# A change to a kernel

A Trainium2 kernel in Tile for eight cores. Each change is traced through the code before it is run; then its result is given, and at the end why.

## The reference

~~~python
import numpy as np
import jax
import jax.numpy as jnp
def _softmax(x, axis=-1):
    return jax.nn.softmax(x, axis=axis)
def _gelu(x):
    return jax.nn.gelu(x, approximate=True)
def _silu(x):
    return jax.nn.silu(x)
def _sigmoid(x):
    return jax.nn.sigmoid(x)
def _layernorm(x, axis=-1, eps=1e-5):
    m = jnp.mean(x, axis=axis, keepdims=True)
    v = jnp.var(x, axis=axis, keepdims=True)
    return (x - m) / jnp.sqrt(v + eps)
def _scatter_add(tgt, idx, src, axis=0):
    return tgt.at[idx].add(src)
def _segment_sum(src, seg, n):
    return jax.ops.segment_sum(src, seg, n)
kernel_name = 'mk_rec_standalone_d1_rec_0c4865'
def setup_float32(seed: int = 0):
    np.random.seed(seed)
    _w = jnp.asarray
    def _rec_inputs():
        import jax
        import jax.numpy as jnp
        _rk = jax.random.key(0)
        r_inputs = -0.000292821 + 1.00034 * jax.random.normal(jax.random.fold_in(_rk, 1), (4096, 32, 64), jnp.float32)
        return r_inputs
    r_inputs = _rec_inputs()
    def _L0_rec_setup():
        import jax, jax.numpy as jnp
        import numpy as np
        F = 32
        def _pair_indices(f):
            i_idx, j_idx = np.triu_indices(f, k=1)
            return (jnp.asarray(i_idx), jnp.asarray(j_idx))
        key = jax.random.key(0)
        k1, k2 = jax.random.split(key)
        B, D = (2048, 64)
        P = F * (F - 1) // 2
        inputs = jax.random.normal(k1, (B, F, D), dtype=jnp.float32)
        W = jax.random.normal(k2, (P, D, D), dtype=jnp.float32) * (1.0 / np.sqrt(D))
        return {'inputs': inputs, 'W': W}
    _L0_rec_all = _L0_rec_setup()
    _L0_rec_in = {k: v for k, v in _L0_rec_all.items() if k in ('W', )}
    del _L0_rec_all
    return {
        "r_inputs": r_inputs,
        "L0_rec_W": _L0_rec_in["W"],
    }
def reference_float32(r_inputs, L0_rec_W):
    import jax
    import jax.numpy as jnp
    def _L0_rec_ref(inputs, W):
        import jax, jax.numpy as jnp
        import numpy as np
        F = 32
        def _pair_indices(f):
            i_idx, j_idx = np.triu_indices(f, k=1)
            return (jnp.asarray(i_idx), jnp.asarray(j_idx))
        i_idx, j_idx = _pair_indices(F)
        vi = inputs[:, i_idx, :]
        vj = inputs[:, j_idx, :]
        vdotw = jnp.einsum('bpd,pde->bpe', vi, W)
        inter = vdotw * vj
        B = inputs.shape[0]
        return inter.reshape(B, -1)
    y = _L0_rec_ref(r_inputs, L0_rec_W)
    return y
def setup_inputs():
    return {k: jnp.asarray(v).astype(jnp.bfloat16) for k, v in setup_float32(0).items()}
def reference(**inputs):
    out = reference_float32(**{k: v.astype(jnp.float32) for k, v in inputs.items()})
    return jax.tree.map(lambda v: v.astype(jnp.bfloat16), out)
~~~

## The kernel

This version passes the check below.

~~~python
from concourse import bass, mybir, masks
from concourse.libnrt import ArmIdentity
from concourse.kernels.custom_comms.operand import get_peer_info
GROUPS = [list(range(8))]
F, D, B = 32, 64, 4096
NT = 4
P_PAIRS = F * (F - 1) // 2
NCH = 8
CU = P_PAIRS // NCH
CC = CU * D
PW = 16
CUTS = [0, 8, 31, CU]
X_FROM = {5: 1, 2: 2, 3: 3}
def input_shard_spec():
    return {}
def off(i):
    return i * (2 * F - i - 1) // 2
def segments(p0, p1):
    res = []
    for i in range(F - 1):
        a, b = max(p0, off(i)), min(p1, off(i + 1))
        if a < b:
            res.append((i, a - off(i), b - off(i)))
    return res
def w_layout():
    lay, widths = [], []
    for c in range(NCH):
        at, pos = [0, 0], {}
        for i, j0, j1 in segments(c * CU, (c + 1) * CU):
            pos[i] = at[i % 2] - j0 * D
            at[i % 2] += (j1 - j0) * D
        lay.append(pos)
        widths.append(at)
    return lay, widths
def kernel(tc, ins, outs):
    nc = tc.nc
    bf = mybir.dt.bfloat16
    f32 = mybir.dt.float32
    POOL = mybir.EngineType.Pool
    x, w, out = ins["r_inputs"], ins["L0_rec_W"], outs[0]
    xf = x.rearrange("b f d -> b (f d)")
    lay, widths = w_layout()
    phys = {a.logical: a.pa for a in (ArmIdentity(k, n=128) for k in range(128))}
    NSUB = len(CUTS) - 1
    with (
        tc.tile_pool(name="const", bufs=1) as cpool,
        tc.tile_pool(name="xt", bufs=2) as xtpool,
        tc.tile_pool(name="stg", bufs=3) as spool,
        tc.tile_pool(name="ps", bufs=4, space=bass.MemoryType.PSUM) as ppool,
    ):
        ident = cpool.tile([128, 128], bf, name="ident")
        W = [cpool.tile([128, max(widths[c])], bf, name=f"W{c}") for c in range(NCH)]
        xts = [cpool.tile([128, F * D], bf, name=f"x{t}") for t in range(NT)]
        xh = cpool.tile([128, F * D], bf, name="xh")
        slots = cpool.tile([128, 7, CC], bf, name="slots")
        shared = [slots[:]] + [W[c][:] for c in range(1, NCH)] + [xts[t][:] for t in range(1, NT)]
        def load_w(c, p0, p1, cond=None):
            res = []
            for i, j0, j1 in segments(p0, p1):
                h = (i % 2) * D
                b = lay[c][i]
                kw = {} if cond is None else {"cond": cond}
                res.append(nc.scalar.dma_start(
                    out=W[c][h:h + D, b + j0 * D:b + j1 * D].rearrange("d (p e) -> d p e", e=D),
                    in_=w[off(i) + j0:off(i) + j1].rearrange("p d e -> d p e"), **kw))
            return res
        with tc.collective(replica_groups=GROUPS, shared_outs=shared, sems=8 + 1 + NSUB + (NCH - 1) + (NT - 1)) as cc:
            arr = [None] + list(cc.sems[0:7])
            credit, local = cc.sems[7], cc.sems[8]
            sub_sem = list(cc.sems[9:9 + NSUB])
            w_sem = [None] + list(cc.sems[9 + NSUB:9 + NSUB + NCH - 1])
            x_sem = [None] + list(cc.sems[9 + NSUB + NCH - 1:])
            masks.make_identity(nc, ident[:])
            XA = (CUTS[1] + 1) * D
            for arm in tc.SwitchCoreId([mybir.EngineType.SP], n=128):
                row = (arm.logical % 8) * NT * 128
                nc.sync.dma_start(out=xts[0][:, 0:XA], in_=xf[row:row + 128, 0:XA])
                nc.sync.dma_start(out=xts[0][:, XA:F * D], in_=xf[row:row + 128, XA:F * D])
            pid = nc.sync.partition_id()
            load_w(0, CUTS[0], CUTS[1])
            load_w(0, CUTS[1], CUTS[2])
            pid_a = nc.scalar.partition_id()
            load_w(0, CUTS[2], CUTS[3], cond=(pid_a == 0))
            def transposes(t, xT, c0, c1, copy):
                for g in range(c0, c1, 8):
                    n = min(8, c1 - g)
                    pt = ppool.tile([128, 1024], bf, name="pt", tag="ps")
                    for q in range(n):
                        c = g + q
                        nc.tensor.transpose(pt[:, q * 128:(q + 1) * 128], xts[t][:, c * 128:(c + 1) * 128], ident[:])
                    copy(xT[:, g * 128:(g + n) * 128], pt[:, 0:n * 128])
            def compute(t, c, p0, p1, xT, stg):
                last = None
                for (i, j0, j1) in segments(p0, p1):
                    h = (i % 2) * D
                    for u0 in range(j0, j1, PW):
                        u1 = min(j1, u0 + PW)
                        n = (u1 - u0) * D
                        b = lay[c][i] + u0 * D
                        ps = ppool.tile([128, PW * D], f32, name="ps", tag="ps")
                        for s in range(0, n, 512):
                            e = min(n, s + 512)
                            nc.tensor.matmul(ps[:, s:e], lhsT=xT[h:h + D, (i // 2) * 128:(i // 2 + 1) * 128],
                                             rhs=W[c][h:h + D, b + s:b + e], start=True, stop=True)
                        o = (off(i) + u0 - c * CU) * D
                        xo = (i + 1 + u0) * D
                        last = nc.vector.tensor_mul(stg[:, o:o + n], ps[:, 0:n], xts[t][:, xo:xo + n])
                return last
            def send(peer, dst, src, sem):
                cc.remote_dma(dst, src, remote_sem=sem, pid=peer.peer_pid, routing_id=peer.peer_routing_id,
                              dma_engine_mask=peer.peer_dma_mask, local_sem=local)
                cc.wait_inc(local, peer.peer_dma_mask.bit_count(), acquire_for_writing=[src], block_collective=True)
            def core_arms():
                for arm in tc.SwitchCoreId([POOL], n=128):
                    r = arm.logical % 8
                    chip = arm.logical - r
                    peers = [get_peer_info(arm.pa, phys[chip + q]) for q in range(8)]
                    back = [get_peer_info(phys[chip + q], arm.pa).peer_dma_mask.bit_count() for q in range(8)]
                    yield r, peers, back
            def store(src, row, c0, c1):
                nc.sync.dma_start(out=out[row:row + 128, c0:c1], in_=src, cond=(pid == 0))
            def aux(k, r, peers, back):
                for c in range(1, NCH):
                    if max(c - 2, 0) != k:
                        continue
                    halves = [W[c][h * D:(h + 1) * D, 0:widths[c][h]] for h in range(2)]
                    if r == 0:
                        cc.wait_inc(w_sem[c], 2 * back[c], acquire=halves)
                    elif r == c:
                        for a in halves:
                            send(peers[0], a, a, w_sem[c])
                if k == 3:
                    for q, t in X_FROM.items():
                        if r == 0:
                            cc.wait_inc(x_sem[t], back[q], acquire=[xts[t][:]])
                        elif r == q:
                            send(peers[0], xts[t][:], xh[:], x_sem[t])
            for t in range(NT):
                xT = xtpool.tile([128, 16 * 128], bf, name="xT")
                if t == 0:
                    transposes(t, xT, 0, 1, nc.vector.tensor_copy)
                else:
                    transposes(t, xT, 0, 16, nc.scalar.copy)
                for c in range(NCH):
                    k = t * NCH + c
                    stg = spool.tile([128, CC], bf, name="stg")
                    if k == 0:
                        for s in range(NSUB):
                            a, b = CUTS[s] * D, CUTS[s + 1] * D
                            last = compute(t, c, CUTS[s], CUTS[s + 1], xT, stg)
                            if s == 1:
                                transposes(t, xT, 1, 16, nc.scalar.copy)
                                load_w(0, CUTS[2], CUTS[3], cond=(pid_a != 0))
                                load_w(1, CU, 2 * CU, cond=(pid_a != 0))
                            if s == 2:
                                first = True
                                for c2 in range(2, NCH):
                                    for ld in load_w(c2, c2 * CU, (c2 + 1) * CU, cond=(pid_a != 0)):
                                        if first:
                                            tc.add_manual_dep(ld.ins, last.ins.name, mybir.DependencyInfo(
                                                mybir.DependencyClass.Sync, mybir.DependencyReason.DATA), reason="order")
                                        first = False
                                for t2 in range(1, NT):
                                    nc.scalar.dma_start(out=xts[t2][:], in_=xf[bass.ds(pid_a * (NT * 128) + t2 * 128, 128), :],
                                                        cond=(pid_a != 0))
                                nc.scalar.dma_start(out=xh[:], in_=xf[bass.ds((pid_a % NT) * 128, 128), :], cond=(pid_a > 1))
                            for r, peers, back in core_arms():
                                if r == 0:
                                    if s == 0:
                                        cc.wait_inc(sub_sem[0], sum(back[1:4]), acquire=[slots[:, 0:3, a:b]])
                                        cc.wait_inc(sub_sem[1], sum(back[4:8]), acquire=[slots[:, 3:7, a:b]])
                                    elif s == 1:
                                        cc.wait_inc(sub_sem[2], sum(back[1:]), acquire=[slots[:, :, a:b]])
                                    else:
                                        for q in range(1, 8):
                                            cc.wait_inc(arr[q], back[q], acquire=[slots[:, q - 1, a:b]])
                                else:
                                    sem = [sub_sem[0 if r < 4 else 1], sub_sem[2], arr[r]][s]
                                    send(peers[0], slots[:, r - 1, a:b], stg[:, a:b], sem)
                                if s == NSUB - 1:
                                    aux(k, r, peers, back)
                        rows = out.rearrange("(r t p) c -> p r t c", r=8, p=128)
                        a, b = CUTS[0] * D, CUTS[1] * D
                        store(stg[:, a:b], 0, a, b)
                        nc.sync.dma_start(out=rows[:, 1:4, 0, a:b], in_=slots[:, 0:3, a:b], cond=(pid == 0))
                        a2, b2 = CUTS[1] * D, CUTS[2] * D
                        store(stg[:, a2:b2], 0, a2, b2)
                        nc.sync.dma_start(out=rows[:, 4:8, 0, a:b], in_=slots[:, 3:7, a:b], cond=(pid == 0))
                        nc.sync.dma_start(out=rows[:, 1:8, 0, a2:b2], in_=slots[:, :, a2:b2], cond=(pid == 0))
                        a, b = CUTS[2] * D, CUTS[3] * D
                        store(stg[:, a:b], 0, a, b)
                        for q in range(1, 8):
                            store(slots[:, q - 1, a:b], q * NT * 128, a, b)
                        continue
                    compute(t, c, c * CU, (c + 1) * CU, xT, stg)
                    for r, peers, back in core_arms():
                        if r == 0:
                            for q in range(1, 8):
                                m = peers[q].peer_dma_mask
                                cc.remote_sem_update(credit, pid=peers[q].peer_pid, routing_id=peers[q].peer_routing_id,
                                                     dma_engine_mask=m & -m, release=[slots[:, q - 1, :]], local_sem=local)
                            cc.wait_inc(local, 7, block_collective=True)
                            for q in range(1, 8):
                                cc.wait_inc(arr[q], back[q], acquire=[slots[:, q - 1, :]])
                        else:
                            cc.wait_inc(credit, 1, block_collective=True)
                            send(peers[0], slots[:, r - 1, :], stg[:], arr[r])
                        aux(k, r, peers, back)
                    store(stg[:], t * 128, c * CC, (c + 1) * CC)
                    for q in range(1, 8):
                        store(slots[:, q - 1, :], q * NT * 128 + t * 128, c * CC, (c + 1) * CC)
~~~

## The check

Each version is built for the chip and then run in the instruction-level simulator with its race detector on. The run must end, and the outputs must be finite and agree with the reference within bounds. A version can fail by a data race, a semaphore race, a deadlock, NaN or inf, wrong values, a read of memory that it has not written, or a refusal by the build. The simulator fills memory that was never written with NaN and refuses most reads of bytes that still belong to an earlier tile. Tile gives a tile its slot at its first write; tiles of one tag take their slots in the order in which the code first writes them, while other ready work may be reordered; a deadlock over slots is found when the kernel is built.

## Change 1, to the kernel above

~~~diff
--- before.py
+++ after.py
@@ -5,12 +5,13 @@
 F, D, B = 32, 64, 4096
 NT = 4
 P_PAIRS = F * (F - 1) // 2
-NCH = 8
+NCH = 16
 CU = P_PAIRS // NCH
 CC = CU * D
 PW = 16
-CUTS = [0, 8, 31, CU]
-X_FROM = {5: 1, 2: 2, 3: 3}
+CUTS = [0, 8, 16, CU]
+HELPER = 1
+X_ROUND = {4: 1, 10: 2, 16: 3}
 def input_shard_spec():
     return {}
 def off(i):
@@ -41,19 +42,18 @@
     xf = x.rearrange("b f d -> b (f d)")
     lay, widths = w_layout()
     phys = {a.logical: a.pa for a in (ArmIdentity(k, n=128) for k in range(128))}
-    NSUB = len(CUTS) - 1
     with (
         tc.tile_pool(name="const", bufs=1) as cpool,
         tc.tile_pool(name="xt", bufs=2) as xtpool,
-        tc.tile_pool(name="stg", bufs=3) as spool,
+        tc.tile_pool(name="stg", bufs=5) as spool,
         tc.tile_pool(name="ps", bufs=4, space=bass.MemoryType.PSUM) as ppool,
     ):
         ident = cpool.tile([128, 128], bf, name="ident")
         W = [cpool.tile([128, max(widths[c])], bf, name=f"W{c}") for c in range(NCH)]
         xts = [cpool.tile([128, F * D], bf, name=f"x{t}") for t in range(NT)]
         xh = cpool.tile([128, F * D], bf, name="xh")
-        slots = cpool.tile([128, 7, CC], bf, name="slots")
-        shared = [slots[:]] + [W[c][:] for c in range(1, NCH)] + [xts[t][:] for t in range(1, NT)]
+        slots = cpool.tile([128, 7, 2, CC], bf, name="slots")
+        shared = [slots[:]] + [W[c][:] for c in range(2, NCH)] + [xts[t][:] for t in range(1, NT)]
         def load_w(c, p0, p1, cond=None):
             res = []
             for i, j0, j1 in segments(p0, p1):
@@ -64,23 +64,20 @@
                     out=W[c][h:h + D, b + j0 * D:b + j1 * D].rearrange("d (p e) -> d p e", e=D),
                     in_=w[off(i) + j0:off(i) + j1].rearrange("p d e -> d p e"), **kw))
             return res
-        with tc.collective(replica_groups=GROUPS, shared_outs=shared, sems=8 + 1 + NSUB + (NCH - 1) + (NT - 1)) as cc:
+        with tc.collective(replica_groups=GROUPS, shared_outs=shared, sems=11) as cc:
             arr = [None] + list(cc.sems[0:7])
-            credit, local = cc.sems[7], cc.sems[8]
-            sub_sem = list(cc.sems[9:9 + NSUB])
-            w_sem = [None] + list(cc.sems[9 + NSUB:9 + NSUB + NCH - 1])
-            x_sem = [None] + list(cc.sems[9 + NSUB + NCH - 1:])
+            credit, local, w_sem, x_sem = cc.sems[7:11]
             masks.make_identity(nc, ident[:])
-            XA = (CUTS[1] + 1) * D
+            xcut = [0] + [(p + 1) * D for p in CUTS[1:-1]] + [F * D]
             for arm in tc.SwitchCoreId([mybir.EngineType.SP], n=128):
                 row = (arm.logical % 8) * NT * 128
-                nc.sync.dma_start(out=xts[0][:, 0:XA], in_=xf[row:row + 128, 0:XA])
-                nc.sync.dma_start(out=xts[0][:, XA:F * D], in_=xf[row:row + 128, XA:F * D])
+                for a, b in zip(xcut, xcut[1:]):
+                    nc.sync.dma_start(out=xts[0][:, a:b], in_=xf[row:row + 128, a:b])
             pid = nc.sync.partition_id()
-            load_w(0, CUTS[0], CUTS[1])
-            load_w(0, CUTS[1], CUTS[2])
+            for a, b in zip(CUTS, CUTS[1:]):
+                load_w(0, a, b)
+            load_w(1, CU, 2 * CU)
             pid_a = nc.scalar.partition_id()
-            load_w(0, CUTS[2], CUTS[3], cond=(pid_a == 0))
             def transposes(t, xT, c0, c1, copy):
                 for g in range(c0, c1, 8):
                     n = min(8, c1 - g)
@@ -117,95 +114,97 @@
                     peers = [get_peer_info(arm.pa, phys[chip + q]) for q in range(8)]
                     back = [get_peer_info(phys[chip + q], arm.pa).peer_dma_mask.bit_count() for q in range(8)]
                     yield r, peers, back
-            def store(src, row, c0, c1):
-                nc.sync.dma_start(out=out[row:row + 128, c0:c1], in_=src, cond=(pid == 0))
+            def exchange(k, stg, a, b, r, peers, back):
+                if r == 0:
+                    for q in range(1, 8):
+                        cc.wait_inc(arr[q], back[q], acquire=[slots[:, q - 1, k % 2, a:b]])
+                else:
+                    send(peers[0], slots[:, r - 1, k % 2, a:b], stg[:, a:b], arr[r])
             def aux(k, r, peers, back):
-                for c in range(1, NCH):
-                    if max(c - 2, 0) != k:
-                        continue
-                    halves = [W[c][h * D:(h + 1) * D, 0:widths[c][h]] for h in range(2)]
+                if 2 <= k < NCH:
+                    halves = [W[k][h * D:(h + 1) * D, 0:widths[k][h]] for h in range(2) if widths[k][h]]
                     if r == 0:
-                        cc.wait_inc(w_sem[c], 2 * back[c], acquire=halves)
-                    elif r == c:
+                        cc.wait_inc(w_sem, len(halves) * back[HELPER], acquire=halves)
+                    elif r == HELPER:
                         for a in halves:
-                            send(peers[0], a, a, w_sem[c])
-                if k == 3:
-                    for q, t in X_FROM.items():
-                        if r == 0:
-                            cc.wait_inc(x_sem[t], back[q], acquire=[xts[t][:]])
-                        elif r == q:
-                            send(peers[0], xts[t][:], xh[:], x_sem[t])
-            for t in range(NT):
-                xT = xtpool.tile([128, 16 * 128], bf, name="xT")
-                if t == 0:
-                    transposes(t, xT, 0, 1, nc.vector.tensor_copy)
-                else:
+                            send(peers[0], a, a, w_sem)
+                if k in X_ROUND:
+                    t = X_ROUND[k]
+                    if r == 0:
+                        cc.wait_inc(x_sem, back[HELPER], acquire=[xts[t][:]])
+                    elif r == HELPER:
+                        send(peers[0], xts[t][:], xh[:], x_sem)
+            rows = out.rearrange("(r t p) c -> p r t c", r=8, p=128)
+            def store(q0, q1, t, k, a, b, step=1):
+                c = k % NCH * CC
+                src = stgs[k][:, a:b] if q0 == 0 else slots[:, q0 - 1:q1 - 1:step, k % 2, a:b]
+                dst = rows[:, 0, t, c + a:c + b] if q0 == 0 else rows[:, q0:q1:step, t, c + a:c + b]
+                nc.sync.dma_start(out=dst, in_=src, cond=(pid == 0))
+            stgs = {}
+            lasts = {}
+            def fetch(k):
+                loads = []
+                if k < NCH:
+                    loads += load_w(k, k * CU, (k + 1) * CU, cond=(pid_a != 0))
+                if k + 2 in X_ROUND:
+                    t = X_ROUND[k + 2]
+                    loads.append(nc.scalar.dma_start(
+                        out=xts[t][:], in_=xf[bass.ds(pid_a * (NT * 128) + t * 128, 128), :], cond=(pid_a != 0)))
+                    loads.append(nc.scalar.dma_start(
+                        out=xh[:], in_=xf[t * 128:(t + 1) * 128, :], cond=(pid_a == HELPER)))
+                if loads and k - 2 in lasts:
+                    tc.add_manual_dep(loads[0].ins, lasts[k - 2].ins.name, mybir.DependencyInfo(
+                        mybir.DependencyClass.Sync, mybir.DependencyReason.DATA), reason="order")
+            xT = xtpool.tile([128, 16 * 128], bf, name="xT")
+            A, B1, E = CUTS[1] * D, CUTS[2] * D, CC
+            stgs[0] = spool.tile([128, CC], bf, name="stg")
+            stgs[1] = spool.tile([128, CC], bf, name="stg")
+            transposes(0, xT, 0, 1, nc.vector.tensor_copy)
+            compute(0, 0, 0, CUTS[1], xT, stgs[0])
+            transposes(0, xT, 1, 2, nc.scalar.copy)
+            for r, peers, back in core_arms():
+                exchange(0, stgs[0], 0, A, r, peers, back)
+            compute(0, 0, CUTS[1], CUTS[2], xT, stgs[0])
+            lasts[0] = compute(0, 0, CUTS[2], CUTS[3], xT, stgs[0])
+            for r, peers, back in core_arms():
+                exchange(0, stgs[0], A, E, r, peers, back)
+            fetch(2)
+            lasts[1] = compute(0, 1, CU, 2 * CU, xT, stgs[1])
+            for r, peers, back in core_arms():
+                exchange(1, stgs[1], 0, E, r, peers, back)
+            transposes(0, xT, 2, 16, nc.scalar.copy)
+            store(0, 1, 0, 0, 0, A)
+            store(0, 1, 0, 0, A, B1)
+            store(1, 2, 0, 0, 0, A)
+            store(2, 8, 0, 0, 0, A, 2)
+            store(0, 1, 0, 0, B1, E)
+            store(1, 2, 0, 0, A, E)
+            store(3, 8, 0, 0, 0, A, 2)
+            store(0, 1, 0, 1, 0, E)
+            store(2, 3, 0, 0, A, E)
+            store(1, 2, 0, 1, 0, E)
+            for q in (4, 6, 3, 5, 7):
+                store(q, q + 1, 0, 0, A, E)
+            for q in range(2, 8):
+                store(q, q + 1, 0, 1, 0, E)
+            for k in range(2, NT * NCH):
+                t, c = divmod(k, NCH)
+                if c == 0:
+                    xT = xtpool.tile([128, 16 * 128], bf, name="xT")
                     transposes(t, xT, 0, 16, nc.scalar.copy)
-                for c in range(NCH):
-                    k = t * NCH + c
-                    stg = spool.tile([128, CC], bf, name="stg")
-                    if k == 0:
-                        for s in range(NSUB):
-                            a, b = CUTS[s] * D, CUTS[s + 1] * D
-                            last = compute(t, c, CUTS[s], CUTS[s + 1], xT, stg)
-                            if s == 1:
-                                transposes(t, xT, 1, 16, nc.scalar.copy)
-                                load_w(0, CUTS[2], CUTS[3], cond=(pid_a != 0))
-                                load_w(1, CU, 2 * CU, cond=(pid_a != 0))
-                            if s == 2:
-                                first = True
-                                for c2 in range(2, NCH):
-                                    for ld in load_w(c2, c2 * CU, (c2 + 1) * CU, cond=(pid_a != 0)):
-                                        if first:
-                                            tc.add_manual_dep(ld.ins, last.ins.name, mybir.DependencyInfo(
-                                                mybir.DependencyClass.Sync, mybir.DependencyReason.DATA), reason="order")
-                                        first = False
-                                for t2 in range(1, NT):
-                                    nc.scalar.dma_start(out=xts[t2][:], in_=xf[bass.ds(pid_a * (NT * 128) + t2 * 128, 128), :],
-                                                        cond=(pid_a != 0))
-                                nc.scalar.dma_start(out=xh[:], in_=xf[bass.ds((pid_a % NT) * 128, 128), :], cond=(pid_a > 1))
-                            for r, peers, back in core_arms():
-                                if r == 0:
-                                    if s == 0:
-                                        cc.wait_inc(sub_sem[0], sum(back[1:4]), acquire=[slots[:, 0:3, a:b]])
-                                        cc.wait_inc(sub_sem[1], sum(back[4:8]), acquire=[slots[:, 3:7, a:b]])
-                                    elif s == 1:
-                                        cc.wait_inc(sub_sem[2], sum(back[1:]), acquire=[slots[:, :, a:b]])
-                                    else:
-                                        for q in range(1, 8):
-                                            cc.wait_inc(arr[q], back[q], acquire=[slots[:, q - 1, a:b]])
-                                else:
-                                    sem = [sub_sem[0 if r < 4 else 1], sub_sem[2], arr[r]][s]
-                                    send(peers[0], slots[:, r - 1, a:b], stg[:, a:b], sem)
-                                if s == NSUB - 1:
-                                    aux(k, r, peers, back)
-                        rows = out.rearrange("(r t p) c -> p r t c", r=8, p=128)
-                        a, b = CUTS[0] * D, CUTS[1] * D
-                        store(stg[:, a:b], 0, a, b)
-                        nc.sync.dma_start(out=rows[:, 1:4, 0, a:b], in_=slots[:, 0:3, a:b], cond=(pid == 0))
-                        a2, b2 = CUTS[1] * D, CUTS[2] * D
-                        store(stg[:, a2:b2], 0, a2, b2)
-                        nc.sync.dma_start(out=rows[:, 4:8, 0, a:b], in_=slots[:, 3:7, a:b], cond=(pid == 0))
-                        nc.sync.dma_start(out=rows[:, 1:8, 0, a2:b2], in_=slots[:, :, a2:b2], cond=(pid == 0))
-                        a, b = CUTS[2] * D, CUTS[3] * D
-                        store(stg[:, a:b], 0, a, b)
+                stgs[k] = spool.tile([128, CC], bf, name="stg")
+                fetch(k + 1)
+                lasts[k] = compute(t, c, c * CU, (c + 1) * CU, xT, stgs[k])
+                for r, peers, back in core_arms():
+                    if r == 0:
                         for q in range(1, 8):
-                            store(slots[:, q - 1, a:b], q * NT * 128, a, b)
-                        continue
-                    compute(t, c, c * CU, (c + 1) * CU, xT, stg)
-                    for r, peers, back in core_arms():
-                        if r == 0:
-                            for q in range(1, 8):
-                                m = peers[q].peer_dma_mask
-                                cc.remote_sem_update(credit, pid=peers[q].peer_pid, routing_id=peers[q].peer_routing_id,
-                                                     dma_engine_mask=m & -m, release=[slots[:, q - 1, :]], local_sem=local)
-                            cc.wait_inc(local, 7, block_collective=True)
-                            for q in range(1, 8):
-                                cc.wait_inc(arr[q], back[q], acquire=[slots[:, q - 1, :]])
-                        else:
-                            cc.wait_inc(credit, 1, block_collective=True)
-                            send(peers[0], slots[:, r - 1, :], stg[:], arr[r])
-                        aux(k, r, peers, back)
-                    store(stg[:], t * 128, c * CC, (c + 1) * CC)
-                    for q in range(1, 8):
-                        store(slots[:, q - 1, :], q * NT * 128 + t * 128, c * CC, (c + 1) * CC)
+                            m = peers[q].peer_dma_mask
+                            cc.remote_sem_update(credit, pid=peers[q].peer_pid, routing_id=peers[q].peer_routing_id,
+                                                 dma_engine_mask=m & -m, release=[slots[:, q - 1, k % 2, :]], local_sem=local)
+                        cc.wait_inc(local, 7, block_collective=True)
+                    else:
+                        cc.wait_inc(credit, 1, block_collective=True)
+                    exchange(k, stgs[k], 0, E, r, peers, back)
+                    aux(k, r, peers, back)
+                for q in range(8):
+                    store(q, q + 1, t, k, 0, E)
~~~

### Trace

1. The diff, hunk by hunk.
 - Constants: `NCH = 16`, so `CU` is 31 and `CC` is 1984. `CUTS = [0, 8, 16, CU]`; `HELPER = 1`; `X_ROUND = {4: 1, 10: 2, 16: 3}`.
 - Pools: stg `bufs=5`. `slots` becomes `[128, 7, 2, CC]`. `shared` drops W1.
 - Semaphores: 11, with one `w_sem` and one `x_sem`.
 - Initial loads: x0 in three pieces, W0 and W1 on every core without a condition.
 - `exchange`, `aux`, `store`, `fetch`: slots indexed by `k % 2`, W[k] and xts sent to core 0 by core 1, prefetch of W[k+1] with `cond=(pid_a != 0)`.
 - Rounds 0 and 1 are unrolled without credit; rounds 2 to 63 are a loop with credit.

2. Space. `slots` is 7·2·1984·2 = 55552 bytes, the same as 7·3968·2 before. The 16 W tiles take at most 16·3968 = 63488 bytes, stg 5·3968 = 19840, xts 16384, xh 4096, xT 8192 and ident 256. The sum is about 167808 bytes, against the roughly 208 KiB usable that the Trainium skill's page on SBUF gives. The ps tag is 4096 bytes, two banks, times 4 buffers: eight banks. It fits.

3. Is x0 there before its first reads? `xcut` is [0, 576, 1088, 2048]. Pairs 0 to 7 are i = 0 with x columns 64 to 576, inside piece one; pairs 8 to 15 end at 1088, and pairs 16 to 30 at 2048. `transposes(0, xT, 0, 1, ...)` gives features 0 and 1. Chunk 1 is pairs 31 to 61: i = 1 with 30 pairs and i = 2 with one. Feature 2 comes from `transposes(0, xT, 1, 2, ...)`, written before chunk 1. Groups 2 to 15 follow before round 2. All covered.

4. Can early increments on `arr[q]` meet the wrong wait? Core q sends 0:A, A:E and round 1 to the same semaphore with no credit. Each `send` ends in `cc.wait_inc(local, ...)`, and the Trainium skill's DMA page states that a semaphore increment is a strongly ordered write landing after earlier writes of that engine. If the remote increment precedes the local one, each group has fully landed before the next begins, so the first count can only come from the first group. How the collective emits the two increments is not printed; nothing printed shows a mix. This is a small residual doubt only.

5. Credit from round 2 on. Core 0 sends credit k, waits local 7, then waits `arr[q]` from all seven cores. A peer waits for credit before its send, so credit k+1 cannot leave before credit k was consumed. `release=[slots[:, q - 1, k % 2, :]]` ties it to the stores of round k-2 from the same half: round 2 reuses half 0 after round 0's stores, round 63 half 1 after round 61's. Peers can therefore not overwrite a half still being stored.

6. Store coverage in rounds 0 and 1. Own columns: 0:A, A:B1, B1:E. Columns 0:A of the others: q = 1, then `slots[:, 1:7:2]` for 2, 4, 6, then `slots[:, 2:7:2]` for 3, 5, 7. Columns A:E: 1, 2, then 4, 6, 3, 5, 7. Round 1: 0, 1, then 2 to 7. Every cell is written once.

7. Who writes xts[1..3] on core 0? `X_ROUND` delivers x1 in round 4, x2 in round 10 and x3 in round 16. They are first read in rounds 16, 32 and 48. The helper fills `xh` in `fetch(2)`, `fetch(8)` and `fetch(14)`, each before the send and, in code order, after the previous send of xh. In time.

8. Who writes W[k] on core 0 before its first read? `load_w(0, ...)` and `load_w(1, ...)` have no condition, so chunks 0 and 1 are present. For 2 to 15 the only local load is in `fetch`: `load_w(k, k * CU, (k + 1) * CU, cond=(pid_a != 0))`, which is skipped on core 0. The only other writer is the helper's `send(peers[0], a, a, w_sem)`, received by `cc.wait_inc(w_sem, len(halves) * back[HELPER], acquire=halves)` under `if 2 <= k < NCH` with `halves` from `W[k]`.

9. When does that run relative to the read? In the loop, `lasts[k] = compute(t, c, c * CU, (c + 1) * CU, xT, stgs[k])` comes first and `aux(k, r, peers, back)` after it, at the end of the same round. For k = 2, c = 2: compute reads `W[2][h:h + D, ...]` on all cores including core 0, with i = 2 and i = 3. `aux(2)` acquires W[2] only afterwards. The removed code used `max(c - 2, 0) != k`, so W2 came in round 0 and W3 in round 1, ahead of their use. The new index removes that lead.

10. Could an ordering elsewhere rescue it? Dependencies follow code order, so the acquire is a write after compute's reads; it can be held behind them, never put before them. Nothing makes core 0's matmuls of round 2 wait for `w_sem`. Could the helper's data still land in time by luck? The helper sends W2 only after it has sent round 0, round 1, received credit 2 and sent round 2, each send with a wait on `local`. Core 0's PE needs only PSUM slots and two or three multiplies after chunk 1. The reads come well ahead of the data.

11. What do those matmuls read? W[2] in pool const, bufs 1, has no earlier tile beneath it and no executed write on core 0, so the bytes are the NaN fill. The products land in ps with `start=True`, pass through `nc.vector.tensor_mul` into core 0's stg, and `store(0, 1, 0, 2, 0, E)` writes rows 0 to 127. The middle trip k = 9 and the last, k = 15, repeat this. Round 18 onwards finds W2 present.

12. The same place also holds a race: the helper's write into core 0's W[2] is not ordered after core 0's matmul reads, because credit 2 releases only `slots`. It shows only when the late remote write arrives, after the reads have already taken the fill.

13. Weighing. Space, semaphore counts, credit and stores close. The certain fault is core 0 multiplying by W[2] before any write reached it, giving NaN in its round 2 product; the unordered remote write comes second. The forecast is a failure with NaN, with an unwritten-memory report or the race as the nearest alternatives.

Verdict before the run: it produces NaN or inf (chance of passing: 4 in 100).

### Result

The version read memory that it had not written, or went out of bounds.

~~~text
concourse.bass_interp.WorkerFailure: Worker process crashed during simulation: 1 (exit code 1)
Worker 1 raised RuntimeError: Attempt to read data for sbuf tensor W2_109 (id: 9) accessed memory that's uninitialized
~~~

## Trying a fix

Steps 8 to 11 found this fault: `W2_109` is `W[2]`, which core 0 multiplies by in round 2 before `aux(2)` acquires it. The message refuses the read instead of yielding NaN. Its 1 numbers a worker; nothing printed ties that to a core.

~~~diff
--- before.py
+++ after.py
@@ -122,6 +122,6 @@
                     send(peers[0], slots[:, r - 1, k % 2, a:b], stg[:, a:b], arr[r])
             def aux(k, r, peers, back):
-                if 2 <= k < NCH:
-                    halves = [W[k][h * D:(h + 1) * D, 0:widths[k][h]] for h in range(2) if widths[k][h]]
+                if 2 <= k + 1 < NCH:
+                    halves = [W[k + 1][h * D:(h + 1) * D, 0:widths[k + 1][h]] for h in range(2) if widths[k + 1][h]]
                     if r == 0:
                         cc.wait_inc(w_sem, len(halves) * back[HELPER], acquire=halves)
@@ -173,4 +173,5 @@
             for r, peers, back in core_arms():
                 exchange(1, stgs[1], 0, E, r, peers, back)
+                aux(1, r, peers, back)
             transposes(0, xT, 2, 16, nc.scalar.copy)
             store(0, 1, 0, 0, 0, A)
~~~

Each of W[2] to W[15] is now acquired one round before its first read, and `fetch(k + 1)` still precedes the helper's send. Space and announced totals stay the same. The remaining risk is a semaphore race the crash hid: `arr`, `credit` and `w_sem` each carry successive groups whose order rests on the sender's `local` wait. That tempers an otherwise good chance. Chance of passing: 66 in 100.

The patched version failed with a semaphore race.

~~~text
concourse.bass_interp.WorkerRaceCondition: Worker process crashed during simulation: 1 (exit code 1)
Worker 1 raised bass_rust.SemaphoreRace: SP (I-111559) waits for semaphore $101 collective_0_88 >= 16, which can be met by core 1 (I-558) (incremented it to 16) and also by core 1 (I-1255) (incremented it to 48): on hardware the wait may pass after either.
~~~

### A second try, on top of the first

The first fault is gone; it had hidden this one. On core 0, SP waits for 16 on what is likely `arr[1]` before storing slot columns 0:A. Core 1 sends 0:A, A:E and round 1, without credit, likely making 16, 32 and 48. `local` lets core 1 issue the next send, but does not order its remote increment after the counted increments or core 0's wait. Step 4's doubt was the fault: the change merged separate semaphores. Later, credit k+1 waits only for the stores of round k-1, so neighbouring rounds on `arr` and `credit` overlap too. Alternating semaphores restore order through that release; 0:A needs its own `head`. Nothing releases neighbouring deliveries on `w_sem`, or those on `x_sem`, against their earlier waits, so here each delivery gets its own semaphore, as before the change.

~~~diff
--- before.py
+++ after.py
@@ -65,7 +65,10 @@
                     in_=w[off(i) + j0:off(i) + j1].rearrange("p d e -> d p e"), **kw))
             return res
-        with tc.collective(replica_groups=GROUPS, shared_outs=shared, sems=11) as cc:
-            arr = [None] + list(cc.sems[0:7])
-            credit, local, w_sem, x_sem = cc.sems[7:11]
+        with tc.collective(replica_groups=GROUPS, shared_outs=shared, sems=18 + (NCH - 2) + (NT - 1)) as cc:
+            arr = [[None] + list(cc.sems[0:7]), [None] + list(cc.sems[7:14])]
+            credit = list(cc.sems[14:16])
+            local, head = cc.sems[16], cc.sems[17]
+            w_sem = [None, None] + list(cc.sems[18:16 + NCH])
+            x_sem = [None] + list(cc.sems[16 + NCH:])
             masks.make_identity(nc, ident[:])
             xcut = [0] + [(p + 1) * D for p in CUTS[1:-1]] + [F * D]
@@ -118,21 +121,21 @@
                 if r == 0:
                     for q in range(1, 8):
-                        cc.wait_inc(arr[q], back[q], acquire=[slots[:, q - 1, k % 2, a:b]])
+                        cc.wait_inc(arr[k % 2][q], back[q], acquire=[slots[:, q - 1, k % 2, a:b]])
                 else:
-                    send(peers[0], slots[:, r - 1, k % 2, a:b], stg[:, a:b], arr[r])
+                    send(peers[0], slots[:, r - 1, k % 2, a:b], stg[:, a:b], arr[k % 2][r])
             def aux(k, r, peers, back):
                 if 2 <= k + 1 < NCH:
                     halves = [W[k + 1][h * D:(h + 1) * D, 0:widths[k + 1][h]] for h in range(2) if widths[k + 1][h]]
                     if r == 0:
-                        cc.wait_inc(w_sem, len(halves) * back[HELPER], acquire=halves)
+                        cc.wait_inc(w_sem[k + 1], len(halves) * back[HELPER], acquire=halves)
                     elif r == HELPER:
                         for a in halves:
-                            send(peers[0], a, a, w_sem)
+                            send(peers[0], a, a, w_sem[k + 1])
                 if k in X_ROUND:
                     t = X_ROUND[k]
                     if r == 0:
-                        cc.wait_inc(x_sem, back[HELPER], acquire=[xts[t][:]])
+                        cc.wait_inc(x_sem[t], back[HELPER], acquire=[xts[t][:]])
                     elif r == HELPER:
-                        send(peers[0], xts[t][:], xh[:], x_sem)
+                        send(peers[0], xts[t][:], xh[:], x_sem[t])
             rows = out.rearrange("(r t p) c -> p r t c", r=8, p=128)
             def store(q0, q1, t, k, a, b, step=1):
@@ -164,5 +167,8 @@
             transposes(0, xT, 1, 2, nc.scalar.copy)
             for r, peers, back in core_arms():
-                exchange(0, stgs[0], 0, A, r, peers, back)
+                if r == 0:
+                    cc.wait_inc(head, sum(back[1:]), acquire=[slots[:, :, 0, 0:A]])
+                else:
+                    send(peers[0], slots[:, r - 1, 0, 0:A], stgs[0][:, 0:A], head)
             compute(0, 0, CUTS[1], CUTS[2], xT, stgs[0])
             lasts[0] = compute(0, 0, CUTS[2], CUTS[3], xT, stgs[0])
@@ -201,9 +207,9 @@
                         for q in range(1, 8):
                             m = peers[q].peer_dma_mask
-                            cc.remote_sem_update(credit, pid=peers[q].peer_pid, routing_id=peers[q].peer_routing_id,
+                            cc.remote_sem_update(credit[k % 2], pid=peers[q].peer_pid, routing_id=peers[q].peer_routing_id,
                                                  dma_engine_mask=m & -m, release=[slots[:, q - 1, k % 2, :]], local_sem=local)
                         cc.wait_inc(local, 7, block_collective=True)
                     else:
-                        cc.wait_inc(credit, 1, block_collective=True)
+                        cc.wait_inc(credit[k % 2], 1, block_collective=True)
                     exchange(k, stgs[k], 0, E, r, peers, back)
                     aux(k, r, peers, back)
~~~

Two uses of one `arr` or `credit` semaphore are now two rounds apart, and the release of that half orders the later after the earlier wait. `head`, each `w_sem` and each `x_sem` serve one announced total. The new cost is 35 collective semaphores against 22 in the passing kernel; a limit on them, or a data race still hidden, is the remaining risk. Space is unchanged, so passing is likelier than not. Chance of passing: 77 in 100.

The patched version passed the check.

The pass confirms that the two patches together remove the refused read and the reported semaphore race; the patched version was not run on a chip. They cure both faults. The second message concerned one wait only, so the splits of `credit`, `w_sem` and `x_sem` are not proven singly, and one `w_sem` per chunk may be more than needed. `head` gives up an overlap: any peer's 0:A store waits for all seven.

## Why change 1 failed

Two rules, both from the collective's semantics, decide the case. By default `cc.wait_inc` only declares a coming count; of this core's accesses to the buffers in `acquire=`, only the later ones wait for it. An acquire written after the matmuls therefore cannot hold them. Before the change, `max(c - 2, 0) != k` delivered W2 in round 0 and W3 in round 1.

For a wait for at least a count, another core's increment outside that count is safe only if it is ordered after the wait or after the increments counted. Before the change, the three groups of round 0 used `sub_sem[0]` or `sub_sem[1]`, then `sub_sem[2]`, then `arr[r]`. Round 1 already waited for a credit that released the whole slot.

A chip is open to the first fault too (not run): nothing there holds core 0's matmuls, so they can multiply by bytes that are not W2, and the product is stored.

The trace in hindsight. Steps 8 to 10 reached the real cause of the first failure. The predicted form was wrong. Step 11, "The products land in ps", and step 13, "a failure with NaN": the simulator refused the read, so no product formed. Step 13 named an unwritten-memory report only as an alternative. Step 10's "it can be held behind them" is wrong as well, though its conclusion stands: the acquire executes nothing that could be held, and of the accesses to `W[2]` only later ones wait for the count.

Step 4, "the first count can only come from the first group", is false, and "small residual doubt only" was too little. The run after the first try reported a later increment from core 1 that could meet the wait as well.

Step 5, "credit k+1 cannot leave before credit k was consumed", is false. The `arr` waits hold no engine, and the release for k+1 covers only the other half, hence round k-1's stores. Two credits could be outstanding on one semaphore. The message names one wait only and does not test this.

Step 13's "Space, semaphore counts, credit and stores close" therefore does not hold for the semaphores or the credit. Step 12's unordered write is absent from the patched version, where the acquire precedes all reads.

To carry over. When a change re-indexes the round in which a buffer arrives from another core, check that the `cc.wait_inc` acquiring it stands in code before the first compute that reads it, on the core whose local load is conditioned off. When slots become double-buffered or groups go out without credit, also check whether one semaphore can now hold the increments of two groups or rounds with nothing that orders the later ones after the earlier wait or after the increments which that wait counted.
